# A change to a kernel

A Trainium2 kernel in raw Bass. Each change is traced through the code before it is run; then its result is given, and at the end why.

## The inputs

From the reference program:

~~~python
kernel_name = 'mk_conv_preact_d4_conv_nchw64_r2_c9aec5'
~~~

The reference program's inputs, by name, type and shape:

~~~text
x: float32 [4, 32, 96, 96]
L0_conv_w_qkv: float32 [96, 32]
L0_conv_rel_h: float32 [1, 14, 1, 4]
L0_conv_rel_w: float32 [1, 1, 14, 4]
L1_conv_W_ih: float32 [512, 32]
L1_conv_W_hh: float32 [512, 128]
L1_conv_b_ih: float32 [512]
L1_conv_b_hh: float32 [512]
L1_conv_W_lin: float32 [32, 128]
L1_conv_b_lin: float32 [32]
L2_conv_p_w: float32 [18, 32, 3, 3]
L2_conv_p_b: float32 [18]
L2_conv_m_w: float32 [9, 32, 3, 3]
L2_conv_m_b: float32 [9]
L2_conv_conv_w: float32 [32, 32, 3, 3]
L3_conv_M: float32 [8, 8]
~~~

## The kernel

This version passes the check below. Parts that the changes do not touch are left out, as marked.

~~~python
import itertools
from contextlib import ExitStack
import concourse.bass as bass
from concourse import mybir
F32 = mybir.dt.float32
BF16 = mybir.dt.bfloat16
I32 = mybir.dt.int32
U32 = mybir.dt.uint32
ALU = mybir.AluOpType
ACT = mybir.ActivationFunctionType
AX = mybir.AxisListType
P = 128
B, C, H, W = 4, 32, 96, 96
J = 4
R = H // J
# ... lines 16 to 18 left out
BLOCK = 8
# ... lines 20 to 22 left out
NB = 6
KEYS = WIN * WIN
HKEYS = KEYS // 2
QS = BLOCK * BLOCK
SCOLS = NB * BLOCK + 2 * HALO
NTERM = 6
ROWS = NTERM * 2 * D
NT = R // BLOCK
NG = 2 * NT
NU = NG * J
KR = 4
SLOTS = 3
PSLOTS = 4
K_TERMS = (slice(0, 3), slice(3, 5), slice(5, 6))
STORES = 6
HID = 128
CHUNKS = ((0, 8), (8, 24), (24, 48), (48, 96))
# ... lines 40 to 46 stand in the diff
NOFF = 2 * NTAP
NOUT = NOFF + NTAP
BLK = 32
NCOL = W // BLK
TROWS = R + 2
TABLE = TROWS * PADW * J
MROWS = 8
CH = MROWS * NCOL
NCH = R // MROWS
UNITS = R * NCOL
GUNITS = NCOL
NGRP = UNITS // GUNITS
GN = GUNITS * BLK
ADDS = 2
NADD = NGRP // ADDS
# ... lines 62 to 77 left out
    of = {"q": G + 2, "k": G + 2, "v": G + 1, "o": G - 1}[kind]
# ... lines 79 to 83 left out
def misc_order():
    order = []
    for G in range(2):
        order += [("k", G, i) for i in range(3)] + [("q", G, 0)]
        if G == 0:
            order += [("v", 0, i) for i in range(3)]
    order += [("max", 0, 0), ("max", 1, 0)]
    for U in range(NU):
        for s in range(3):
            if s == 2 and U + 2 < NU:
                order.append(("max", U + 2, 0))
            if use_at(U // J, U % J, s):
                order.append(use_at(U // J, U % J, s))
    return order + [("o", NG - 1, 0), ("o", NG - 1, 1)]
MISC = misc_order()
# ... lines 99 to 109 stand in the diff
        done = upto
    return due
def first_point(due, units):
    return next(i for i, n in enumerate(due) if n >= units)
def convolution_points(due):
    convolve_at, add_at = [], []
    for k in range(B * NGRP):
        at = first_point(due, GUNITS * (k + 1)) + 2
        if k % ADDS == 0 and k:
            at = max(at, add_at[-1] + 1)
        convolve_at.append(at)
        if k % ADDS == ADDS - 1:
            add_at.append(at + 2)
    return convolve_at, add_at
# ... lines 124 to 133 stand in the diff
    w_q, w_k, w_v, rel, head_mask, head_rows, ones_rows = l0
    w_ih, w_hh, b_ih, b_hh, w_lin, b_lin = l1
    conv_w, out_bias, pix_base, out_w, identity, quarter = l2
    m_left, m_right, same_block = l3
    tables = [nc.dram_tensor(f"sample_table{p}", [TABLE, 4 * C], F32, kind="Internal").ap() for p in range(B)]
    k_parts = nc.dram_tensor("k_parts", [2, P, NTERM, NB * KEYS], BF16, kind="Internal").ap()
    q_parts = nc.dram_tensor("q_parts", [2, P, NTERM, NB * 2 * QS], BF16, kind="Internal").ap()
    x_parts = nc.dram_tensor("x_parts", [2, P, 3, W, R], BF16, kind="Internal").ap()
    ctx = ExitStack()
    with ctx:
        def sb(name, shape, dt=F32, where=ctx):
            return where.enter_context(nc.sbuf_tensor(name, shape, dt))
        def sem(name):
            return ctx.enter_context(nc.semaphore(name))
        x = sb("x", [P, B, XR, W])
# ... lines 149 to 200 left out
        with ExitStack() as a1:
# ... lines 202 to 206 left out
            prod = sb("prod", [HID, 2, 2, W], where=a1)
# ... lines 208 to 210 left out
            whh = sb("whh", [HID, 4 * HID], where=a1)
            wlin = sb("wlin", [HID, C], where=a1)
        with ExitStack() as a2:
            near = sb("near", [P, TROWS + 1, PADW + 1], where=a2)
            tab = sb("tab", [PADW, TROWS, J, 4 * C], where=a2)
            base = sb("base", [P, NCH, CH, NOFF], where=a2)
            cw = sb("cw", [P, NTAP, J * BLK], where=a2)
# ... lines 218 to 243 left out
        lin_ps = [bank[5][:, 0:LIN * R], bank[6][:, 0:LIN * R]]
        lin_joint = bank[5][:, 0:2 * LIN * R]
# ... lines 246 to 249 left out
        x_loaded = [[sem(f"x_loaded{p}{i}") for i in range(3)] for p in range(B)]
# ... lines 251 to 295 left out
        x_added = sem("x_added")
# ... lines 297 to 302 left out
        steps_in = sem("steps_in")
# ... lines 304 to 313 left out
        lin_added = [sem(f"lin_added{a}") for a in range(2)]
        halo_in = sem("halo_in")
        base_in = sem("base_in")
        taps_in = sem("taps_in")
# ... lines 318 to 353 left out
        def _(sp):
            def load_x(p):
                for i in range(3):
                    rows = slice((0, 11, 19)[i], (11, 19, XR)[i])
                    sp.dma_start(x[:, p, rows, :], x_in[p, :, rows, :]).then_inc(x_loaded[p][i], 16)
            def store_k(p, G, i):
                GG = NG * p + G
                sp.wait_ge(*((k_cast, 2 * GG + i + 1) if i < 2 else (k_split, GG + 1)))
                terms = K_TERMS[i]
                sp.dma_start(k_parts[G % 2, :, terms, :],
                             kp[:, i].rearrange("p b n -> p (b n)").unsqueeze(1).to_broadcast(
                                 [P, terms.stop - terms.start, NB * KEYS])).then_inc(parts_stored[G % 2], 16)
            def store_q(p, G):
                sp.wait_ge(q_split, NG * p + G + 1)
                for terms in K_TERMS:
                    sp.dma_start(q_parts[G % 2, :, terms, :],
                                 qp[:, 0:terms.stop - terms.start].rearrange("p i b s q -> p i (b s q)")).then_inc(parts_stored[G % 2], 16)
            def stacks_free(p, G):
                for j in range(KR):
                    wait(sp, stacked[j], 32 * (NG * p + G - 1))
            def load_stack(p, U):
                G, j = U // J, U % J
                sp.wait_ge(parts_stored[G % 2], 16 * STORES * (NG // 2 * p + G // 2 + 1))
                wait(sp, st_done, NB * (NU * p + U - KR + 1))
                for stack, parts in ((kst[0:ROWS, j].rearrange("p a k n -> p a (k n)"), k_parts),
                                     (qst[0:ROWS, j].rearrange("p a k s q -> p a (k s q)"), q_parts)):
                    sp.dma_start(stack, parts[G % 2, C * j:C * (j + 1)].rearrange("(g r) t n -> (r t) g n", r=2 * D)).then_inc(
                        stacked[j], 16)
            def place_maxima(p, U):
                sp.wait_ge(m_split, 2 * (NU * p + U + 1))
                for i in range(2):
# ... lines 385 to 391 stand in the diff
                    store_q(p, G)
                    for i in range(3):
                        store_k(p, G, i)
                    if G == 0:
                        for U in range(KR):
                            load_stack(p, U)
                for U in range(2):
                    place_maxima(p, U)
                for U in range(NU):
                    G, b = U // J, U % J
                    if b == 2 and G + 2 < NG:
                        stacks_free(p, G + 2)
                        store_q(p, G + 2)
                    if U + KR < NU:
                        load_stack(p, U + KR)
                    if U + 2 < NU:
                        place_maxima(p, U + 2)
                    if b == 2 and G + 2 < NG:
                        store_k(p, G + 2, 0)
                    if b == 3 and G + 2 < NG:
# ... lines 412 to 420 stand in the diff
                        sp.wait_ge(part_ready, n + 1)
                        sp.dma_start(x_parts[a, :, :, first:last, :], part[:, a, :, 0:last - first, :]).then_inc(parts_out, 16)
                        sp.wait_ge(parts_out, 16 * (n + 1))
                        for row, piece in enumerate((0, 1, 2, 0)):
                            sp.dma_start(xs[C * row:C * (row + 1), a, :, first:last, :].rearrange("c j t f -> c j (t f)"),
                                         x_parts[a, :, piece, first:last, :].rearrange("(j c) t f -> c j (t f)", j=J)).then_inc(
                                             xs_in[k][a], 16)
            def prepare(p):
                for a in range(2):
                    sp.wait_ge(lin_added[a], W // LIN * (p // 2 + 1))
                wait(sp, tab_stored, 16 * len(TSTORES) * p)
                sp.wait_ge(x_added, 2 * NG * ATTENDED[p])
                sp.dma_start(base[:, :, :, :].rearrange("p m u n -> p (m u n)"), pix_base).then_inc(base_in, 16)
                sp.dma_start(cw[:, :, :].rearrange("p t o -> p (t o)"), conv_w).then_inc(taps_in, 16)
                sp.dma_start(x[C:P, p, HALO - 1, :], x[0:P - C, p, HALO + R - 1, :]).then_inc(halo_in, 16)
                sp.dma_start(x[0:P - C, p, HALO + R, :], x[C:P, p, HALO, :]).then_inc(halo_in, 16)
                rows_of = tables[p].rearrange("(r s j) k -> s r (j k)", s=PADW, j=J)
                for a, b, low, high in TSTORES:
                    sp.wait_ge(tab_low, len(TURNS) * p + low)
                    sp.wait_ge(tab_high, (len(TURNS) - 1) * p + high)
                    sp.dma_start(rows_of[:, a:b, :], tab[:, a:b].rearrange("s r j k -> s r (j k)")).then_inc(tab_stored, 16)
            def store_rows(p):
                for r in range(NT):
                    sp.wait_ge(row_added, 2 * (NT * p + r + 1))
                    sp.dma_start(out[p, :, BS * r:BS * (r + 1), :], image(p)[:, BS * r:BS * (r + 1), :]).then_inc(out_stored, 16)
            for p in range(B):
# ... lines 447 to 458 stand in the diff
            prepare(3)
            store_rows(2)
            store_rows(3)
            sp.wait_ge(out_stored, 16 * NT * B)
        @block.gpsimd
        def _(pool):
            n = 0
            def then(ins):
                nonlocal n
                ins.then_inc(pool_step, 1)
                n += 1
                pool.wait_ge(pool_step, n)
            pool.memset(eps[:, :], GN_EPS).then_inc(fills_set, 1)
            pool.wait_ge(temps_in, 16 * TEMPS)
# ... lines 473 to 490 left out
            for p in range(B):
                pool.wait_ge(tab_stored, 16 * len(TSTORES) * (p + 1))
                for u in range(UNITS):
                    uu = UNITS * p + u
# ... lines 495 to 505 left out
        def _(act):
            gn_count = 0
            for dst, src in ((quart[:, :], quarter), (wk[:, :], w_k), (wq[:, :], w_q), (wv[:, :], w_v), (relb[:, :], rel),
                             (hmask[:, :], head_mask), (ident[:, :], identity)):
                act.dma_start(dst, src).then_inc(consts_in, 16)
            for dst, src in ((wih, w_ih), (bias_a[0:96], b_ih), (bias_b[0:96], b_hh), (ml, m_left), (mr, m_right), (same, same_block)):
                act.dma_start(dst, src).then_inc(temps_in, 16)
            for dst, src in ((hrows[:, :, :, :, :].rearrange("p b k s c -> p (b k s c)"), head_rows),
                             (blin[:, :], b_lin), (wout[:, :, :].rearrange("p t o -> p (t o)"), out_w), (obias[:, :], out_bias)):
                act.dma_start(dst, src).then_inc(later_in, 16)
# ... lines 516 to 524 left out
            def attention(p):
# ... lines 526 to 558 left out
                def read_v(G, i):
                    act.wait_ge(misc_done, NM * p + MISC_NUMBER["v", G, i] + 1)
                    if NG * p + G >= 2:
                        act.wait_ge(pv_done, NB * (NU * p + J * (G - 1)))
                    act.activation(v[:, G % 2, 4 * i:4 * i + 4, :, :, 0:D].rearrange("p t b h d -> p t (b h) d"),
                                   misc_ps[0:HKEYS, :].rearrange("p (t m d) -> p t m d", t=4, d=D), ACT.Copy).then_inc(v_ready, 1)
                def read_o(G, i):
                    GG = NG * p + G
                    act.wait_ge(misc_done, NM * p + MISC_NUMBER["o", G, i] + 1)
                    wait(act, x_added, 2 * (GG - 1) + i + 1)
                    act.activation(sums_in[:, i].rearrange("p k n -> p (k n)"), misc_ps[:, 0:NB * QS], ACT.Copy).then_inc(sums_in_done, 1)
                def exps(U, blk):
                    n = NB * (NU * p + U) + blk
                    act.wait_ge(st_done, n + 1)
                    wait(act, pv_done, n - PSLOTS + 1)
# ... lines 574 to 580 stand in the diff
                windows(0)
                read_q(0)
                cast_q(0, 0)
                cast_k(0, 0)
                cast_q(0, 1)
                cast_k(0, 1)
                for i in range(3):
                    read_v(0, i)
                read_q(1)
                cast_q(1, 0)
                cast_k(1, 0)
                cast_q(1, 1)
                cast_k(1, 1)
                for U in range(NU):
                    G, b = U // J, U % J
# ... lines 596 to 618 left out
            def lstm(pair):
                def cast_part(k, a, i):
                    n = 2 * (len(CHUNKS) * pair + k) + a
                    T = CHUNKS[k][1] - CHUNKS[k][0]
                    if i == 0:
                        act.wait_ge(y_ready, n + 1)
                    else:
                        act.wait_ge(y_rest, n + 1)
                    act.activation(part[:, a, i, 0:T], xn[:, a, 0:T], ACT.Copy).then_inc(part_cast, 1)
                for a in range(2):
                    normalise()
                for k in range(2):
                    for i in range(2):
                        for a in range(2):
                            cast_part(k, a, i)
                for t in range(W):
                    tt = W * pair + t
                    h = W * (t % 2)
                    if JOINT[pair]:
                        act.wait_ge(g_done[0], tt + 1)
                        wait(act, prods_done[0], tt)
                        act.activation(gc[:, :, 0, :], gates_all[:, 2 * h:2 * h + 2 * W].rearrange("p (a n) -> p a n", a=2), ACT.Tanh)
                        act.wait_ge(ifo_done[0], tt + 1)
                        wait(act, hid_done[0], tt)
                        act.activation(sig[:, :, :, :].rearrange("p a g n -> p g a n"),
                                       gates_all[:, 512:2048].rearrange("p (g m) -> p g m", g=3)[:, :, 2 * h:2 * h + 2 * W].rearrange(
                                           "p g (a n) -> p g a n", a=2), ACT.Sigmoid).then_inc(ifo_act[0], 1)
                        act.wait_ge(cell_done[0], tt + 1)
                        act.activation(tcell[:, :, :], gc[:, :, 1, :], ACT.Tanh).then_inc(tanh_done[0], 1)
                    for a in range(0 if JOINT[pair] else 2):
                        act.wait_ge(g_done[a], tt + 1)
                        wait(act, prods_done[a], tt)
                        act.activation(gc[:, a, 0, :], gates[a][:, h:h + W], ACT.Tanh)
                        act.wait_ge(ifo_done[a], tt + 1)
                        wait(act, hid_done[a], tt)
                        act.activation(sig[:, a, :, :], gates[a][:, GATE_I:GATE_I + 6 * W].rearrange("p (g n) -> p g n", g=3)[:, :, h:h + W],
                                       ACT.Sigmoid).then_inc(ifo_act[a], 1)
                        act.wait_ge(cell_done[a], tt + 1)
                        act.activation(tcell[:, a, :], gc[:, a, 1, :], ACT.Tanh).then_inc(tanh_done[a], 1)
                    for k, at in ((2, 2), (3, 10)):
                        if t in (at, at + 1, at + 2, at + 3):
                            cast_part(k, (t - at) % 2, (t - at) // 2)
            def prepare(p):
# ... lines 662 to 673 left out
                def offsets(m):
                    n = NCH * p + m
# ... lines 676 to 681 left out
                def masks(m):
                    n = NCH * p + m
# ... lines 684 to 697 left out
                for m in range(NCH):
                    offsets(m)
                    masks(m)
            def transform(p):
                def normed(r):
                    n = NT * p + r
                    wait(act, row_turned, n - 1)
                    rows = x[:, p, HALO + BS * r:HALO + BS * (r + 1), :].rearrange("p h (c w) -> p c h w", w=PAIR)
                    act.activation(xr[:, r % 2].rearrange("p c (h w) -> p c h w", w=PAIR), rows, ACT.Identity,
                                   bias=shift[:, p % 2, 3:4], scale=rstd[:, p % 2, 3:4]).then_inc(row_normed, 1)
                def evacuate(r):
                    n = NT * p + r
                    act.wait_ge(row_turned, n + 1)
                    wait(act, row_multiplied, n - 1)
                    for i, (a, b) in enumerate(HALVES):
                        act.activation(xt[:, r % 2, a:b, :], t_ps[i][:, 0:P * (b - a)].rearrange("p (c n) -> p c n", n=P),
                                       ACT.Copy).then_inc(turned_out, 1)
                normalise()
                act.wait_ge(tab_stored, 16 * len(TSTORES) * (3, 3, 4, 4)[p])
                for r in range(NT):
                    normed(r)
                for r in range(NT):
# ... lines 720 to 731 stand in the diff
            prepare(3)
            transform(2)
            transform(3)
        @block.vector
        def _(dve):
            gn_count = 0
            records_made = 0
            point_count = 0
            units_done = 0
            adds_done = 0
            def combine(p, kind, records):
                nonlocal gn_count
                i = gn_count
                par = p % 2
                dve.wait_ge(stats_done, records_made)
# ... lines 747 to 788 left out
            def point():
# ... lines 790 to 795 left out
                while adds_done < B * NADD and ADD_AT[adds_done] <= i:
                    add_rows(adds_done)
                    adds_done += 1
            def points(n):
                for i in range(n):
                    point()
            def attention(p):
# ... lines 803 to 837 left out
                def row_max(U, j):
                    f = NB * (NU * p + U) + j
# ... lines 840 to 842 left out
                def split_max(U):
                    UU = NU * p + U
# ... lines 845 to 847 left out
                    src = misc_ps[0:2 * NB, 0:P]
                    dve.tensor_scalar(mparts[:, U % 2, 0, :], src, -1.0, None, ALU.mult).then_inc(m_split, 1)
                    dve.wait_ge(m_split, 2 * UU + 1)
                    dve.scalar_tensor_tensor(out=mparts[:, U % 2, 1, :], in0=src, scalar=-1.0, in1=mparts[:, U % 2, 0, :],
                                             op0=ALU.mult, op1=ALU.subtract).then_inc(m_split, 1)
                def read_sums(U):
                    UU = NU * p + U
# ... lines 855 to 860 left out
                def add_attention(G, i):
                    n = 2 * (NG * p + G) + i
                    dve.wait_ge(sums_in_done, n + 1)
                    dve.reciprocal(sums_in[:, i, 1, :], sums_in[:, i, 1, :]).then_inc(recip_done, 1)
                    dve.wait_ge(recip_done, n + 1)
                    dve.tensor_tensor(sums_in[:, i, 0, :], sums_in[:, i, 0, :], sums_in[:, i, 1, :], ALU.mult).then_inc(quot_done, 1)
                    dve.wait_ge(quot_done, n + 1)
                    top = BLOCK * (G // 2)
                    rows = image(p)[:, top:top + BLOCK, NB * BLOCK * (G % 2):NB * BLOCK * (G % 2 + 1)].rearrange(
                        "p i (t b j) -> p t b i j", b=2, j=BLOCK)[:, :, i]
                    dve.tensor_tensor(rows, sums_in[:, i, 0, :].rearrange("p (t i j) -> p t i j", i=BLOCK, j=BLOCK), rows,
                                      ALU.add).then_inc(x_added, 1)
                    if G % 2 == 1 and i == 1:
                        dve.wait_ge(x_added, n + 1)
                        for k in range(2):
                            half = top + BLOCK // 2 * k
                            record(p, 1, 2 * (G // 2) + k, image(p)[:, half:half + BLOCK // 2, :].rearrange("p h w -> p (h w)"))
# ... lines 878 to 884 stand in the diff
                    dve.wait_ge(x_loaded[p][i // 2], 16)
                    record(p, 0, i, image(p)[:, 4 * i:4 * i + 4, :].rearrange("p h w -> p (h w)"))
                point()
                combine(p, 0, 6)
                dve.tensor_scalar(x[0:C, p, 0:HALO, :], x[0:C, p, 0:HALO, :], 0.0, mean[0:C, p % 2, 0:1],
                                  ALU.mult, ALU.add).then_inc(pads_mean, 1)
                dve.tensor_scalar(x[P - C:P, p, HALO + R:XR, :], x[P - C:P, p, HALO + R:XR, :], 0.0, mean[P - C:P, p % 2, 0:1],
                                  ALU.mult, ALU.add).then_inc(pads_mean, 1)
                dve.wait_ge(consts_in, 16 * 7)
                dve.wait_ge(pads_mean, 2 * (p + 1))
                for G in range(2):
                    load_strip(G)
                for i in range(3):
                    read_k(0, i)
# ... lines 899 to 922 left out
                for U in range(NU):
                    G, b = U // J, U % J
                    for s in range(3):
# ... lines 926 to 929 left out
                        if ahead < NU:
                            for k in range(2):
                                row_max(ahead, (2 * s + 2 + k) % NB)
                        if s == 2 and U + 2 < NU:
# ... lines 934 to 954 left out
            def lstm(pair):
# ... lines 956 to 972 left out
                def add_linear(g, a):
                    n = W // LIN * pair + g
                    p = 2 * pair + a
                    dve.wait_ge(lin_done[a], n + 1)
                    cols = image(p)[:, :, LIN * g:LIN * (g + 1)]
                    dve.scalar_tensor_tensor(out=cols, in0=lin_ps[a].rearrange("p (t f) -> p f t", f=R), scalar=blin[:, 0:1],
                                             in1=cols, op0=ALU.add, op1=ALU.add).then_inc(lin_added[a], 1)
                    if g % 2 == 1:
                        dve.wait_ge(lin_added[a], n + 1)
                        k = g // 2
                        record(p, 2, k, image(p)[:, :, 2 * LIN * k:2 * LIN * (k + 1)])
                def add_linear_joint(g):
                    n = W // LIN * pair + g
                    dve.wait_ge(lin_done[0], n + 1)
                    for a in range(2):
                        cols = image(2 * pair + a)[:, :, LIN * g:LIN * (g + 1)]
                        dve.scalar_tensor_tensor(out=cols, in0=lin_joint[:, LIN * R * a:LIN * R * (a + 1)].rearrange("p (t f) -> p f t", f=R),
                                                 scalar=blin[:, 0:1], in1=cols, op0=ALU.add, op1=ALU.add).then_inc(lin_added[a], 1)
                    if g % 2 == 1:
                        k = g // 2
                        for a in range(2):
                            dve.wait_ge(lin_added[a], n + 1)
                            record(2 * pair + a, 2, k, image(2 * pair + a)[:, :, 2 * LIN * k:2 * LIN * (k + 1)])
# ... lines 996 to 1011 left out
                for t in range(W):
                    tt = W * pair + t
                    if JOINT[pair]:
# ... lines 1015 to 1022 left out
                    for a in range(0 if JOINT[pair] else 2):
# ... lines 1024 to 1031 left out
                    if t % LIN == 2 and t > LIN:
                        if JOINT[pair]:
                            add_linear_joint(t // LIN - 1)
                        for a in range(0 if JOINT[pair] else 2):
                            add_linear(t // LIN - 1, a)
# ... lines 1037 to 1045 left out
                if JOINT[pair]:
                    add_linear_joint(W // LIN - 1)
                for a in range(0 if JOINT[pair] else 2):
                    add_linear(W // LIN - 1, a)
            def prepare(p):
# ... lines 1051 to 1058 left out
                                        tab_high, 1)
                combine(p, 2, 6)
                dve.tensor_scalar(x[0:C, p, HALO - 1, :], x[0:C, p, HALO - 1, :], 0.0, mean[0:C, p % 2, 2:3],
                                  ALU.mult, ALU.add).then_inc(near_pads, 1)
                dve.tensor_scalar(x[P - C:P, p, HALO + R:HALO + R + 2, :], x[P - C:P, p, HALO + R:HALO + R + 2, :], 0.0,
                                  mean[P - C:P, p % 2, 2:3], ALU.mult, ALU.add).then_inc(near_pads, 1)
                dve.memset(near[:, :, 0:1], 0.0).then_inc(near_pads, 1)
                dve.memset(near[:, :, 1 + W:PADW + 1], 0.0).then_inc(near_pads, 1)
                wait(dve, tab_stored, 16 * len(TSTORES) * p)
                for n, i in enumerate(HIGH_ORDER):
                    high(i)
                    if n % 4 == 3:
                        point()
                point()
                for m in range(NCH):
# ... lines 1074 to 1081 stand in the diff
                def then(ins):
                    nonlocal k
                    ins.then_inc(chain, 1)
                    k += 1
                    dve.wait_ge(chain, k)
                rows, cols = flo[:, :, 0:NTAP], flo[:, :, NTAP:NOFF]
                part_of = gt[:, :, 0:NTAP]
                flat = gt[:, :, NTAP:NOFF]
                dve.wait_ge(off_out, 2 * n + 2)
                if m == 0:
                    dve.wait_ge(base_in, 16 * (p + 1))
                wait(dve, mask_done, n)
                dve.transpose(raw[:, :, :].rearrange("p u o -> p (u o)"), ot[:, :]).then_inc(raw_done, 1)
                dve.wait_ge(raw_done, n + 1)
                then(dve.tensor_tensor(pos[:, :, :], raw[:, :, 0:NOFF], base[:, m], ALU.add))
                then(dve.tensor_scalar(pos[:, :, :], pos[:, :, :], 0.0, float(PADW - 1), ALU.max, ALU.min))
                then(dve.tensor_copy(posi[:, :, :], pos[:, :, :]))
                then(dve.tensor_copy(flo[:, :, :], posi[:, :, :]))
                then(dve.tensor_tensor(gt[:, :, :], flo[:, :, :], pos[:, :, :], ALU.is_gt))
                then(dve.tensor_tensor(flo[:, :, :], flo[:, :, :], gt[:, :, :], ALU.subtract))
                then(dve.tensor_tensor(frac[:, :, :], pos[:, :, :], flo[:, :, :], ALU.subtract))
                then(dve.tensor_scalar(rest[:, :, :], frac[:, :, :], -1.0, 1.0, ALU.mult, ALU.add))
                then(dve.tensor_scalar(part_of, rows, float(R), None, ALU.is_ge))
                for j in range(2, J):
                    then(dve.scalar_tensor_tensor(out=part_of, in0=rows, scalar=float(R * j), in1=part_of, op0=ALU.is_ge, op1=ALU.add))
                then(dve.scalar_tensor_tensor(out=flat, in0=rows, scalar=float(PADW), in1=cols, op0=ALU.mult, op1=ALU.add))
                then(dve.tensor_scalar(flat, flat, float(J), None, ALU.mult))
                dve.scalar_tensor_tensor(out=index[:, n % SLOTS2], in0=part_of, scalar=float(1 - R * PADW * J), in1=flat,
                                         op0=ALU.mult, op1=ALU.add).then_inc(index_ready, 1)
# ... lines 1111 to 1119 left out
            def transform(p):
                def add(r):
                    n = NT * p + r
                    dve.wait_ge(row_multiplied, n + 1)
                    for i, (a, b) in enumerate(HALVES):
                        rows = image(p)[:, BS * r:BS * (r + 1), PAIR * a:PAIR * b].rearrange("p h (c w) -> p c h w", w=PAIR)
                        dve.wait_ge(row_normed, n + 1)
                        dve.tensor_tensor(rows, o_ps[i][:, 0:P * (b - a)].rearrange("p (c h w) -> p c h w", h=BS, w=PAIR), rows,
                                          ALU.add).then_inc(row_added, 1)
                combine(p, 3, NADD)
                for r in range(NT):
                    add(r)
                    if p < B - 1:
                        point()
                if p < B - 1:
# ... lines 1135 to 1148 stand in the diff
            points(REST[3])
            transform(2)
            points(REST[4])
            transform(3)
        @block.tensor
        def _(pe):
            gn_count = 0
            point_count = 0
            groups_done = 0
            def combine():
                nonlocal gn_count
                i = gn_count
                pe.wait_ge(gn_aggr, i + 1)
                pe.matmul(mean_ps, quart[:, :], mv[:, 0:1], start=True, stop=True).then_inc(gn_mean, 1)
                pe.wait_ge(gn_dev, i + 1)
# ... lines 1164 to 1174 left out
            def point():
# ... lines 1176 to 1178 left out
                while groups_done < B * NGRP and CONVOLVE_AT[groups_done] <= i:
                    convolve(groups_done)
                    groups_done += 1
            def points(n):
                for i in range(n):
                    point()
            def attention(p):
                def misc_free(n):
# ... lines 1187 to 1198 left out
                    if kind == "max":
                        pe.wait_ge(m_split, 2 * (NU * p + of) + 2)
                def project(kind, G, i):
# ... lines 1202 to 1209 left out
                    elif kind == "o":
                        pe.wait_ge(pv_read, NU * p + J * (G + 1))
# ... lines 1212 to 1231 left out
                def maxima(U):
                    misc_free(MISC_NUMBER["max", U, 0])
                    pe.wait_ge(s_read, NB * (NU * p + U + 1))
                    pe.transpose(misc_ps[0:2 * NB, 0:P], mx[:, U % 2].rearrange("p a k -> p (a k)"), ident[:, :]).then_inc(misc_done, 1)
                def fill(U, j):
                    UU = NU * p + U
# ... lines 1238 to 1247 left out
                def turned_scores(U, blk):
                    UU = NU * p + U
# ... lines 1250 to 1260 left out
                def sums(U, s):
                    UU = NU * p + U
# ... lines 1263 to 1279 left out
                pe.wait_ge(edges_zero, 2 * CLEARED[p])
# ... lines 1281 to 1288 left out
                pe.wait_ge(ones_in, 16 * CLEARED[p])
                pe.wait_ge(ones_set, CLEARED[p])
# ... lines 1291 to 1298 left out
                for U in range(NU):
                    G, b = U // J, U % J
                    for s in range(3):
                        point()
                        ahead = U + 2 + s // 2
                        if ahead < NU:
                            for k in range(2):
                                fill(ahead, (2 * s + 2 + k) % NB)
                        for k in range(2):
                            if s < 2:
                                turned_scores(U, 2 * (s + 1) + k)
                            elif U + 1 < NU:
                                turned_scores(U + 1, k)
                        if s == 2 and U + 2 < NU:
# ... lines 1313 to 1322 left out
            def lstm(pair):
# ... lines 1324 to 1340 left out
                def recurrence(a, t):
# ... lines 1342 to 1344 left out
                    for n, g in enumerate((2, 0, 1, 3)):
                        w = slice(HID * g, HID * (g + 1))
                        mm = pe.matmul(gate(a, n)[:, h:h + W], whh[:, w], hist[:, a, (t - 1) % HIST, :], start=False, stop=True,
# ... lines 1348 to 1368 left out
                def recurrence_joint(t):
                    tt = W * pair + t
                    pe.wait_ge(hid_done[0], tt)
                    for n, g in enumerate((2, 0, 1, 3)):
                        at = 512 * n + 2 * W * (t % 2)
                        mm = pe.matmul(gates_all[:, at:at + 2 * W], whh[:, HID * g:HID * (g + 1)], hist[:, :, (t - 1) % HIST, :],
# ... lines 1375 to 1379 left out
                def linear_joint(g):
                    for a in range(2):
                        wait(pe, lin_added[a], W // LIN * pair + g)
                    at = LIN * g % HIST
                    for j in range(J):
                        mm = pe.matmul(lin_joint[C * j:C * (j + 1), :], wlin[:, :], hist[:, :, at:at + LIN, R * j:R * (j + 1)],
                                       start=True, stop=True)
                    mm.then_inc(lin_done[0], 1)
                def linear(a, g):
                    wait(pe, lin_added[a], W // LIN * pair + g)
                    at = LIN * g % HIST
                    for j in range(J):
                        mm = pe.matmul(lin_ps[a][C * j:C * (j + 1), :], wlin[:, :], hist[:, a, at:at + LIN, R * j:R * (j + 1)],
                                       start=True, stop=True)
                    mm.then_inc(lin_done[a], 1)
                for a in range(2):
                    combine()
                if pair == 0:
# ... lines 1398 to 1404 stand in the diff
                        if t > 0:
                            recurrence_joint(t)
                        if t % LIN == 0 and t > 0:
                            linear_joint(t // LIN - 1)
                        if t % 2 == 1 and t + 1 < W:
                            inputs_joint(t + 1)
                        point()
                    pe.wait_ge(hid_done[0], W * (pair + 1))
                    linear_joint(W // LIN - 1)
                    return
                for a in range(2):
                    inputs(a, 0)
                for t in range(W):
                    for a in range(2):
                        if t > 0:
                            recurrence(a, t)
                        if t % LIN == 0 and t > 0:
                            linear(a, t // LIN - 1)
# ... lines 1423 to 1426 left out
                    point()
                for a in range(2):
                    pe.wait_ge(hid_done[a], W * (pair + 1))
                    linear(a, W // LIN - 1)
            def prepare(p):
                def turn(i):
                    pe.wait_ge(near_ready, 5 * p + min(i // 4 + 1, 3) if i < 12 else 5 * p + i - 8)
                    if i >= 4:
                        pe.wait_ge(tab_low, len(TURNS) * p + i - 3)
                        pe.wait_ge(tab_high, (len(TURNS) - 1) * p + HIGH_AT[i - 4])
                    for n, r in enumerate(TURNS[i]):
                        dst = turn_ps[i % 4][0:PADW, 2 * P * n:2 * P * (n + 1)].rearrange("p (j s c) -> p s j c", j=J, c=C)
                        for s in range(2):
                            mm = pe.transpose(dst[:, s], near[:, r, s:s + PADW], ident[:, :])
                    mm.then_inc(tab_turned, 1)
                def offsets(m):
                    n = NCH * p + m
                    if m == 0:
                        pe.wait_ge(taps_in, 16 * (p + 1))
                    for half in range(2):
                        wait(pe, off_out, 2 * (n - 1) + half + 1)
                        for tap in range(NTAP):
                            top = MROWS * m + MROWS // 2 * half + tap // 3
                            mm = pe.matmul(off_ps[half][:, 0:CH // 2 * BLK], cw[:, tap, :],
                                           near[:, top:top + MROWS // 2, tap % 3:tap % 3 + W], start=(tap == 0), stop=(tap == NTAP - 1))
                        mm.then_inc(off_done, 1)
                        point()
                combine()
                for i in range(len(TURNS)):
                    turn(i)
                    if i % 4 == 3:
                        point()
# ... lines 1459 to 1466 stand in the diff
                def turn(r):
                    n = NT * p + r
                    pe.wait_ge(row_normed, n + 1)
                    wait(pe, turned_out, 2 * n)
                    for c in range(NPAIR):
                        i = c // FIRST
                        mm = pe.transpose(t_ps[i][:, P * (c - FIRST * i):P * (c - FIRST * i + 1)], xr[:, r % 2, c, :], ident[:, :])
                    mm.then_inc(row_turned, 1)
                def multiply(r):
                    n = NT * p + r
                    pe.wait_ge(turned_out, 2 * n + 2)
                    wait(pe, row_added, 2 * n)
                    for c in range(NPAIR):
                        i = c // FIRST
                        mm = pe.matmul(o_ps[i][:, P * (c - FIRST * i):P * (c - FIRST * i + 1)], xt[:, r % 2, c, :], kron[:, :],
                                       start=True, stop=True)
                    mm.then_inc(row_multiplied, 1)
                combine()
                turn(0)
                for r in range(NT):
                    if r + 1 < NT:
                        turn(r + 1)
                    multiply(r)
                    if p < B - 1:
                        point()
                if p < B - 1:
                    point()
            pe.wait_ge(consts_in, 16 * 7)
            pe.wait_ge(later_in, 16 * 4)
# ... lines 1496 to 1509 stand in the diff
            points(REST[3])
            transform(2)
            points(REST[4])
            transform(3)
def kernel(**inputs):
    import numpy as np
    import concourse.bacc as bacc
    from concourse.bass_utils import run_bass_kernel_spmd
    a = {k: np.asarray(v) for k, v in inputs.items()}
    nc = bacc.Bacc("TRN2", target_bir_lowering=False, num_devices=1)
    arrays = {}
    def put(name, array):
        array = np.ascontiguousarray(array)
        arrays[name] = array
# ... lines 1524 to 1539 left out
    for b, pair, s in itertools.product(range(2), repeat=3):
# ... lines 1541 to 1552 left out
    l1 = [put("w_ih", np.tile(a["L1_conv_W_ih"].T, (4, 1))), put("w_hh", a["L1_conv_W_hh"].T),
          put("b_ih", bias_rows(a["L1_conv_b_ih"])), put("b_hh", bias_rows(a["L1_conv_b_hh"])),
          put("w_lin", a["L1_conv_W_lin"].T), put("b_lin", np.tile(a["L1_conv_b_lin"], J)[:, None])]
    conv_w = np.zeros((C, NTAP, BLK), np.float32)
    conv_w[:, :, 0:NOUT] = np.concatenate([a["L2_conv_p_w"], a["L2_conv_m_w"]]).transpose(1, 2, 3, 0).reshape(C, NTAP, NOUT)
# ... lines 1558 to 1560 left out
    base = np.zeros((P, R, NCOL, 2, NTAP), np.float32)
    base[:, :, :, 0, :] = 1 + (R * (p // BLK))[:, None, None, None] + np.arange(R)[:, None, None] + (tap // 3 - 1)
    base[:, :, :, 1, :] = 1 + (p % BLK)[:, None, None, None] + BLK * np.arange(NCOL)[:, None] + (tap % 3 - 1)
    out_w = a["L2_conv_conv_w"].transpose(1, 2, 3, 0).reshape(C, NTAP, C)
    l2 = [put("conv_w", diagonal(conv_w)), put("out_bias", bias.reshape(P, 1)), put("pix_base", base.reshape(P, -1)),
# ... lines 1566 to 1573 left out
    x_in = put("x_in", np.stack([padded[:, :, R * j:R * j + XR] for j in range(J)], axis=1).reshape(B, P, XR, W))
    out = nc.dram_tensor("out", [B, P, R, W], F32, kind="ExternalOutput").ap()
    network(nc, x_in, l0, l1, l2, l3, out)
    result = run_bass_kernel_spmd(nc, [arrays], core_ids=[0])
    return result.results[0]["out"].reshape(B, J, C, R, W).transpose(0, 2, 1, 3, 4).reshape(B, C, H, W)
~~~

## The check

Each version is built for the chip and then run in the instruction-level simulator with its race detector on. The run must end, and the outputs must be finite and agree with the reference within bounds. A version can fail by a data race, a semaphore race, a deadlock, NaN or inf, wrong values, a read of memory that it has not written, or a refusal by the build. The simulator fills memory that was never written with NaN and refuses most reads of bytes that still belong to an earlier tile.

## Change 1, to the kernel above

~~~diff
--- before.py
+++ after.py
@@ -40,7 +40,7 @@
 CHUNK = max(b - a for a, b in CHUNKS)
 LIN = 8
 GATE_I = 512 - 2 * W
-JOINT = (False, True)
+JOINT = (False, False)
 HIST = 16
 NTAP = 9
 PADW = W + 2
@@ -99,11 +99,18 @@
 NM = len(MISC)
 MISC_NUMBER = {use: n for n, use in enumerate(MISC)}
 def due_units():
-    stages = ((2 * (6 + 3 * NU) + W + PREP_POINTS, 0),
-              (6 + 3 * NU, 47), (PREP_POINTS, 55),
-              (6 + 3 * NU, 101), (W, 130), (PREP_POINTS, 138),
-              (REST[0], 138 + REST[0]), (NT + 1, 153), (NT + 1, 156), (TABLE_POINTS, 160), (2, 162), (REST[1], 162 + REST[1]), (2, 171),
-              (REST[2], 171 + REST[2]), (2, 196), (REST[3], 196 + REST[3]), (NT + 1, 230), (REST[4] - FLUSH, B * UNITS), (FLUSH, B * UNITS))
+    stages = [(B * (6 + 3 * NU) + 2 * W + PREP_POINTS, 0)]
+    for p in range(1, B):
+        stages.append((LEAD[p] + TABLE_POINTS, BEGIN[p]))
+        for m in range(NCH):
+            stages.append((2, CHUNK_AT[p][m]))
+            if m < NCH - 1:
+                stages.append((GAPS[p][m], CHUNK_AT[p][m] + GAPS[p][m]))
+        stages.append((REST[p], CHUNK_AT[p][-1] + REST[p]))
+        if p == 2:
+            stages += [(NT + 1, 153), (NT + 1, 156)]
+        if p == 3:
+            stages += [(NT + 1, 230), (58, B * UNITS), (FLUSH, B * UNITS)]
     due, done = [], 0
     for n, upto in stages:
         due += [done + (upto - done) * (i + 1) // n for i in range(n)]
@@ -124,10 +131,14 @@
 TABLE_POINTS = 4
 PREP_POINTS = TABLE_POINTS + 2 * NCH
 FLUSH = 8
-REST = (13, 7, 23, 30, 58 + FLUSH)
-TABLES_BEFORE = (0, 0, 1, 2)
-CLEARED = (1, 1, 2, 3)
-ATTENDED = (2, 3, 4, 4)
+LEAD = (0, 4, 0, 0)
+BEGIN = (0, 4, 80, 160)
+CHUNK_AT = ((), (6, 28, 52), (82, 100, 124), (162, 171, 196))
+GAPS = ((), (20, 22), (16, 22), (7, 23))
+REST = (0, 24, 26, 30, 58 + FLUSH)
+TABLES_BEFORE = (0, 0, 0, 0)
+CLEARED = (1, 1, 1, 1)
+ATTENDED = (4, 4, 4, 4)
 DUE = due_units()
 CONVOLVE_AT, ADD_AT = convolution_points(DUE)
 def network(nc, x_in, l0, l1, l2, l3, out):
@@ -385,7 +396,7 @@
                     sp.dma_start(qst[ROWS + i:ROWS + i + 1, U % KR], mparts[0:2 * NB, U % 2, i, :]).then_inc(m_placed[U % KR], 16)
             def attention(p):
                 wait(sp, tab_stored, 16 * len(TSTORES) * TABLES_BEFORE[p])
-                if p != 1:
+                if p == 0:
                     sp.dma_start(kst[ROWS:ROWS + 2].rearrange("p l a k n -> p (l a k n)"), ones_rows).then_inc(ones_in, 16)
                 for G in range(2):
                     stacks_free(p, G)
@@ -412,9 +423,10 @@
                         store_k(p, G + 2, 1)
                         store_k(p, G + 2, 2)
             def sequence_parts(pair):
-                sp.wait_ge(x_added, 4 * NG * (pair + 1))
-                for dst, src in ((whh[:, :], w_hh), (wlin[:, :], w_lin)):
-                    sp.dma_start(dst, src).then_inc(steps_in, 16)
+                if pair == 0:
+                    sp.wait_ge(x_added, 2 * NG * B)
+                    for dst, src in ((whh[:, :], w_hh), (wlin[:, :], w_lin)):
+                        sp.dma_start(dst, src).then_inc(steps_in, 16)
                 for k, (first, last) in enumerate(CHUNKS):
                     for a in range(2):
                         n = 2 * (len(CHUNKS) * pair + k) + a
@@ -447,12 +459,12 @@
                 load_x(p)
             attention(0)
             attention(1)
+            attention(2)
+            attention(3)
             sequence_parts(0)
+            sequence_parts(1)
             prepare(0)
-            attention(2)
             prepare(1)
-            attention(3)
-            sequence_parts(1)
             prepare(2)
             store_rows(0)
             store_rows(1)
@@ -574,7 +586,7 @@
                     act.activation(pt[:, n % PSLOTS].rearrange("p a c n -> p (a c n)"), st_ps[n % SLOTS][0:HKEYS, :],
                                    ACT.Exp).then_inc(exp_done, 1)
                 normalise()
-                if p != 1:
+                if p == 0:
                     act.activation(v[:, :, :, :, :, D:D + 1].rearrange("p l t b h d -> p (l t b h) d"),
                                    ident[0:HKEYS, 0:1].unsqueeze(1).to_broadcast([HKEYS, 2 * NB * 2 * J * HEADS, 1]), ACT.Copy,
                                    scale=0.0, bias=1.0).then_inc(ones_set, 1)
@@ -720,12 +732,12 @@
                     evacuate(r)
             attention(0)
             attention(1)
+            attention(2)
+            attention(3)
             lstm(0)
+            lstm(1)
             prepare(0)
-            attention(2)
             prepare(1)
-            attention(3)
-            lstm(1)
             prepare(2)
             transform(0)
             transform(1)
@@ -878,7 +890,7 @@
                 if p == 0:
                     dve.memset(pv_ps[:, :], 0.0).then_inc(pv_zero, 1)
                 wait(dve, tab_stored, 16 * len(TSTORES) * TABLES_BEFORE[p])
-                if p != 1:
+                if p == 0:
                     dve.memset(strip[:, 0, :, 0:HALO], 0.0).then_inc(edges_zero, 1)
                     dve.memset(strip[:, 1, :, SCOLS - HALO:SCOLS], 0.0).then_inc(edges_zero, 1)
                 for i in range(6):
@@ -1074,8 +1086,8 @@
                     point()
                     pixel_math(p, m)
                     point()
-                    if p == B - 1 and m < NCH - 1:
-                        points(REST[1 + m])
+                    if p > 0 and m < NCH - 1:
+                        points(GAPS[p][m])
             def pixel_math(p, m):
                 n = NCH * p + m
                 k = n * MATH
@@ -1135,14 +1147,16 @@
                     point()
             attention(0)
             attention(1)
+            attention(2)
+            attention(3)
             lstm(0)
+            lstm(1)
             prepare(0)
-            attention(2)
+            points(LEAD[1])
             prepare(1)
-            attention(3)
-            lstm(1)
+            points(REST[1])
             prepare(2)
-            points(REST[0])
+            points(REST[2])
             transform(0)
             transform(1)
             prepare(3)
@@ -1398,7 +1412,7 @@
                     pe.wait_ge(weights_ready, 1)
                     pe.wait_ge(later_in, 16 * 4)
                 pe.wait_ge(bias_ones, pair + 1)
-                pe.wait_ge(steps_in, 32 * (pair + 1))
+                pe.wait_ge(steps_in, 32)
                 if JOINT[pair]:
                     inputs_joint(0)
                     for t in range(W):
@@ -1459,8 +1473,8 @@
                 point()
                 for m in range(NCH):
                     offsets(m)
-                    if p == B - 1 and m < NCH - 1:
-                        points(REST[1 + m])
+                    if p > 0 and m < NCH - 1:
+                        points(GAPS[p][m])
                 pe.wait_ge(tab_low, len(TURNS) * (p + 1))
                 pe.wait_ge(tab_high, (len(TURNS) - 1) * (p + 1))
             def transform(p):
@@ -1496,14 +1510,16 @@
             pe.wait_ge(pv_zero, 1)
             attention(0)
             attention(1)
+            attention(2)
+            attention(3)
             lstm(0)
+            lstm(1)
             prepare(0)
-            attention(2)
+            points(LEAD[1])
             prepare(1)
-            attention(3)
-            lstm(1)
+            points(REST[1])
             prepare(2)
-            points(REST[0])
+            points(REST[2])
             transform(0)
             transform(1)
             prepare(3)
~~~

### Trace

1. The hunks in order.
 - `JOINT` becomes `(False, False)`: lstm(1) takes the per-`a` branches, with `gates[a]`, `lin_ps[0]` in bank 5 and `lin_ps[1]` in bank 6.
 - `due_units` and its constants: new stages, `LEAD`, `BEGIN`, `CHUNK_AT`, `GAPS`, `REST`; `TABLES_BEFORE` all 0, `CLEARED` all 1, `ATTENDED` all 4.
 - SP `attention`: the `kst` ones rows are loaded for p = 0 only (`ones_in`).
 - SP `sequence_parts`: `whh` and `wlin` are loaded once (`steps_in` ends at 32).
 - SP order: four attentions, both sequences, prepare(0), prepare(1), prepare(2), store_rows(0) and (1).
 - ACT: the ones in `v` are set for p = 0 only; same reordering.
 - DVE: the `strip` edges are cleared for p = 0 only; `GAPS` points inside prepare; same reordering with LEAD and REST points.
 - PE: `steps_in` wait fixed at 32, `GAPS` points, same reordering.

2. Point counts. Do DVE, PE and `due_units` agree? The first stage counts 4 attentions, 2·96 lstm points and the 4+6 points of prepare(0). For p = 1: LEAD 4 plus TABLE 4, then 2, 20, 2, 22, 2, then REST[1] = 24. DVE issues points(4), 4 table points, two per chunk, the gaps 20 and 22, then points(24). PE prints the matching calls. For p = 2, LEAD is 0 and `points(REST[2])` gives 26; transforms 0 and 1 give NT+1 = 4 each. For p = 3, 30 points and 4 follow, then 58+8 = REST[4]. The printed counts agree.

3. Do the due units outrun the indices? UNITS = 24·3 = 72. During prepare(1) due stays at or below 52, inside image 0. REST[1] ends at 76, past 72, after prepare(1)'s pixel math. Prepare(2) ends at 124, below 144; REST[2] ends at 150, after prepare(2). Prepare(3) runs from 156 to 196, below 216. No gather is demanded before its index by these numbers.

4. The one-time initialisations. The ones rows of `kst`, the ones in `v` and the edges of `strip` were renewed because prepare or lstm intervened before attention 2 and 3. Now nothing but attention runs between them, as it already did between attention 0 and 1. PE waits `ones_in` at 16·1, `ones_set` at 1 and `edges_zero` at 2, which the single p = 0 increments reach. No hang follows there.

5. `whh` and `wlin`. One load, two increments of 16, total 32; PE waits 32. The load waits `x_added` at 2·NG·B, so attention is over. Lstm(1) reuses the weights, provided nothing writes over them before it ends. Could prepare(0) do that?

6. SP `prepare(0)`. The wait is `sp.wait_ge(lin_added[a], W // LIN * (p // 2 + 1))`, which for p = 0 is 12·1 = 12. That is the end of lstm(0). The `tab_stored` wait is 0, and `x_added` was already at its full count for sequence_parts(0). SP reaches prepare(0) once sequence_parts(1) has sent its last chunk; ACT casts that chunk at t = 10 to 13 of lstm(1). So `base` and `cw` can be written while lstm(1) runs from about t = 14 to 95. In the old order lstm(1) came after prepare(1), so 12 was enough for p = 0. `base` and `cw` belong to `a2`, while `prod`, `whh` and `wlin` belong to `a1`, a separate scope closed before. How far the two overlap depends on omitted allocation lines. Before `base`, `a2` holds `near`, 27·99·4 = 10692 bytes, and `tab`, 26·4·128·4 = 53248, so `base` starts about 63940 bytes in. Whether a live `a1` buffer lies there is not printed. The hazard is likely but not proven by this step.

7. Next, prepare(0) to prepare(1) on SP, now adjacent. Does anything keep prepare(1)'s `base` and `cw` DMAs off prepare(0)'s readers? Neither tensor is indexed by p: `sp.dma_start(base[:, :, :, :]..., pix_base)` and `sp.dma_start(cw[:, :, :]..., conv_w)` write the same bytes each time.
 - For p = 1 the waits are `lin_added` at 12, `tab_stored` at 16·len(TSTORES)·1 and `x_added` at 2·NG·4.
 - The first and last are already met.
 - `tab_stored` counts the stores of `tab` for image 0. SP issues these on `tab_low` and `tab_high`, that is, on the evacuation of table turns.

8. The readers of image 0. PE runs all of `turn(i)` first, and only then `offsets(m)` for m = 0, 1, 2, whose matmuls read `cw[:, tap, :]`. DVE runs the `high(i)` evacuations first, and only then `pixel_math(0, m)`, which reads `base[:, m]`. Hence the stores need only the turning stage; none of the printed SP waits requires an `off_done` or a DVE mask step.
 - First trip: offsets(0) and pixel_math(0, 0) may run while SP waits for the stores.
 - Last trip: pixel_math(0, 2) reads `base[:, 2]` well after the stores were issuable, with no edge towards SP.

9. Could another edge close it? The tab store's completion does not depend on `off_done`, `raw_done` or `chain`. Before the change, `ATTENDED[1]` was 3, so prepare(1) waited for `x_added` of attention(2), which DVE performs after pixel_math(0, 2). That wait covered these reads. With `ATTENDED[1] = 4` and every attention ahead of prepare(0), it is met in advance and orders nothing. The bytes written happen to equal the bytes there, but the accesses are still unordered.

10. Prepare(1) to prepare(2) repeats the case: `lin_added` at 24 is complete before prepare(0) finishes its DVE work, and `tab_stored` at 2·16·len(TSTORES) again precedes offsets(1) and pixel_math(1, m). Here `GAPS[1]` puts 20 and 22 points between the chunks, widening the window. Prepare(3) is safe: store_rows(0) and (1) wait on `row_added`, which DVE reaches after prepare(2).

11. Could a refill of `xs` by sequence_parts(1) hit lstm(0)? SP waits `part_ready` of pair 1, which comes from lstm(1) work; the lines raising it are left out. No fault is claimed.

12. Weighing. The Trainium skill's DMA engine page states that the ordering a kernel author has is the completion semaphore, and none ties the reads of `base` and `cw` to the second write. Step 7 holds on every schedule as a missing edge; step 6 may be met earlier and is of the same kind. No cyclic wait was found, nor a value error ahead of these. The forecast is a data race, on `base` or `cw` at the latest when prepare(1) reloads them.

Verdict before the run: it fails with a data race (chance of passing: 6 in 100).

### Result

The version failed with a data race.

~~~text
RaceCondition: Single-core race (core 0)
WRITE(base) without proper synchronization with prior op READ(prod) which is DVE instruction #2079, but this WRITE is only synchronized with DVE instructions through #2065. The current op is SDMA packets on HWDGE queue of SP (qSPDynamicHW) engines 0,1,2,3,4,5,6,7,8,9,10,11,12,13,14,15 (#623 on engine 0).
Prior Instruction I-20428 : DVE TensorTensor wait:S[tanh_done0]>=113 out=[dt.float32@gc_set+96:[[384, 128], [1, 96]]] in=[dt.float32@prod_set:[[384, 128], [1, 96]], dt.float32@prod_set+96:[[384, 128], [1, 96]]] op=AluOpType.add  update:S[cell_done0]++1
Current Instruction I-1179 :  SP DMACopy wait:S[x_added]>=48 out=[dt.float32@base_set:[[1296, 128], [1, 1296]]] in=[dt.float32@pix_base_set:[[1296, 128], [1, 1296]]] queue=qSPDynamicHW mode=Copy oob_is_err=True cce_op=AluOpType.bypass single_packet=False ant_dge_precooked=True  update:S[base_in]+=16
~~~

## Trying a fix

Step 6: the `tanh_done0` count 113 is t = 16 of lstm(1); its #2079 reads `prod`, while SP's `base` write covers DVE through #2065. SP needs `lin_added` at 24; ACT likely likewise before `near`. Steps 7 to 10 need `index_ready` at `NCH * p`, after both tensors' readers.

~~~diff
--- before.py
+++ after.py
@@ -440,5 +440,6 @@
             def prepare(p):
                 for a in range(2):
-                    sp.wait_ge(lin_added[a], W // LIN * (p // 2 + 1))
+                    sp.wait_ge(lin_added[a], W // LIN * 2)
+                wait(sp, index_ready, NCH * p)
                 wait(sp, tab_stored, 16 * len(TSTORES) * p)
                 sp.wait_ge(x_added, 2 * NG * ATTENDED[p])
@@ -737,4 +738,6 @@
             lstm(0)
             lstm(1)
+            for a in range(2):
+                act.wait_ge(lin_added[a], W // LIN * 2)
             prepare(0)
             prepare(1)
~~~

The count 24 comes after the last linear addition, so lstm(1) is over before SP or ACT writes the later scope. The last `index_ready` of an image follows its `base` reads and, through `off_out`, its `cw` reads. Neither wait needs later SP work, so no cycle appears. The remaining risk is in left-out lines: statistics kept per `p % 2` could be overwritten now that both sequences precede prepare(0), which would give wrong values. Chance of passing: 66 in 100.

The patched version passed the check.

The run confirms that the repaired order is enough in the simulator; the patched version was not run on a chip. The patch cures the fault. It gives up the loads' overlap with lstm(1), and the halo copies now also wait for `index_ready`.

The count 113 is raised at t = 16, but the add that waits for it, #2079, belongs to t = 17. ACT's wait, and the path from the `cw` reads through `off_out`, rest on left-out lines, and no hunk ran alone.

## Why change 1 failed

The rule, from the code and the message: a DMA write to a reused buffer must be ordered, by a wait or an explicit drain, directly or through other waits, after every earlier read and write of the bytes beneath it by the compute engines. In the first kernel lstm(1) came after `prepare(0)` and `prepare(1)`, so a wait of 12 sufficed.

A chip can be harmed: lstm(1) runs on to t = 95 and uses its buffer, while the DMA writes the same bytes. The Trainium skill's DMA page says that the DMA engines do not wait on semaphores, so the wait has to stand on SP before it issues the load.

The trace in hindsight. The forecast was right, and step 6, which holds, decided it. It left open whether `base` lies on a live `a1` buffer, because the allocation lines are left out; the message settles that with `prod`.

The reloads of `base` and `cw` in steps 7 to 10 are a second missing edge that the code shows, but the failing run stopped earlier, so no run showed it. The patched version orders them with `index_ready`. Step 11 rested on left-out lines; the later pass names no fault there.

To carry over. When a change moves phases that share memory through closed scopes, recompute the wait thresholds before a DMA write into the reused bytes: together, or with an explicit drain, directly or through other waits, they must cover the compute engines' last use of those bytes in each phase that now comes before the write, and buffers loaded repeatedly need an edge from their previous readers on the compute engines.
